# A change to a kernel

A Trainium2 kernel in Tile for eight cores. Each change is traced through the code before it is run; then its result is given, and at the end why.

## The inputs

From the reference program:

~~~python
kernel_name = 'mk_decoder_preln_d1_seqx_r8_658dee'
~~~

The reference program's inputs, by name, type and shape, before any split over the cores:

~~~text
x: bfloat16 [2, 512, 128]
ctx_768: bfloat16 [2, 32, 96]
L0_attn_W_attn: bfloat16 [128, 384]
L0_attn_b_attn: bfloat16 [384]
L0_attn_W_proj: bfloat16 [128, 128]
L0_attn_b_proj: bfloat16 [128]
L0_xattn_Wq: bfloat16 [128, 1024]
L0_xattn_Wk: bfloat16 [96, 1024]
L0_xattn_Wv: bfloat16 [96, 1024]
L0_xattn_Wo: bfloat16 [1024, 128]
L0_xattn_bo: bfloat16 [128]
L0_ffn_router_w: bfloat16 [8, 128]
L0_ffn_gate_w: bfloat16 [8, 352, 128]
L0_ffn_up_w: bfloat16 [8, 352, 128]
L0_ffn_down_w: bfloat16 [8, 128, 352]
~~~

## The kernel

This version passes the check below.

~~~python
import math
from concourse import mybir
import concourse.bass as bass
F32 = mybir.dt.float32
F32R = mybir.dt.float32r
F16 = mybir.dt.float16
BF = mybir.dt.bfloat16
U32 = mybir.dt.uint32
ACT = mybir.ActivationFunctionType
ALU = mybir.AluOpType
AX = mybir.AxisListType
EPS = 1e-5
RS8 = 8.0 ** -0.5
def input_shard_spec():
    eight = ("core_a", "core_b", "hbm")
    four = ("core_b", "hbm")
    return {
        "x": ("core_a", None, None),
        "ctx_768": ("core_a", None, None),
        "L0_xattn_Wq": (None, four),
        "L0_xattn_Wk": (None, four),
        "L0_xattn_Wv": (None, four),
        "L0_xattn_Wo": (four, None),
        "L0_ffn_gate_w": (eight, None, None),
        "L0_ffn_up_w": (eight, None, None),
        "L0_ffn_down_w": (eight, None, None),
    }
def kernel(tc, ins, outs):
    nc = tc.nc
    E = mybir.EngineType
    with tc.sbuf_pool(name="sb", bufs=1) as sb, tc.psum_pool(name="psM", bufs=3) as psM, \
            tc.psum_pool(name="psW", bufs=1) as psW:
        with tc.manual_schedule(engines={E.PE, E.DVE, E.Activation, E.Pool, E.SP}):
            body(tc, nc, ins, outs[0], sb, psM, psW)
def body(tc, nc, ins, out, sb, psM, psW):
    V, S, G, T = nc.vector, nc.scalar, nc.gpsimd, nc.tensor
    D = nc.sync
    x = ins["x"][0]
    groups = [list(range(8))]
    WT = 1088
    AB = 272
    def t(name, shape, dt):
        return sb.tile(shape, dt, name=name)
    def pm(shape, dt, name):
        return psM.tile(shape, dt, name=name, tag="m")
    wqkv = t("wqkv", [128, 384], BF)
    D.dma_start(out=wqkv[:], in_=ins["L0_attn_W_attn"][:, :])
    S.preload_act_table_set("natural_log_exp_and_others")
    pid_a = S.partition_id()
    pid_v = V.partition_id()
    xo4 = t("xo4", [128, 4, 128], BF)
    D.dma_start(out=xo4[:], in_=x.rearrange("(p j) d -> p j d", j=4))
    xo = t("xo", [128, 1, 128], BF)
    xk = t("xk", [128, 4, 128], BF)
    D.dma_start(out=xk[:, 0:2, :], in_=x[0:256, :].rearrange("(k p) d -> p k d", k=2))
    D.dma_start(out=xk[:, 2:4, :], in_=x[256:512, :].rearrange("(k p) d -> p k d", k=2))
    brow = t("brow", [1, 640], BF)
    D.dma_start(out=brow[:, 0:384], in_=ins["L0_attn_b_attn"][None, :])
    ctx = t("ctx", [32, 96], BF)
    D.dma_start(out=ctx[:], in_=ins["ctx_768"][0])
    rw = t("rw", [8, 128], BF)
    D.dma_start(out=rw[:], in_=ins["L0_ffn_router_w"][:, :])
    cwq = t("cwq", [128, 256], BF)
    D.dma_start(out=cwq[:], in_=ins["L0_xattn_Wq"][:, :])
    cwk = t("cwk", [96, 256], BF)
    D.dma_start(out=cwk[:], in_=ins["L0_xattn_Wk"][:, :])
    cwv = t("cwv", [96, 256], BF)
    D.dma_start(out=cwv[:], in_=ins["L0_xattn_Wv"][:, :])
    cwo = t("cwo", [128, 2, 128], BF)
    D.dma_start(out=cwo[:], in_=ins["L0_xattn_Wo"].rearrange("(c p) f -> p c f", c=2))
    gn = t("gn", [88, 4, 128], BF)
    un = t("un", [88, 4, 128], BF)
    dn = t("dn", [128, 352], BF)
    D.dma_start(out=gn[:], in_=ins["L0_ffn_gate_w"][0].rearrange("(c p) h -> p c h", c=4))
    D.dma_start(out=un[:], in_=ins["L0_ffn_up_w"][0].rearrange("(c p) h -> p c h", c=4))
    D.dma_start(out=dn[:], in_=ins["L0_ffn_down_w"][0])
    wp = t("wp", [128, 128], BF)
    D.dma_start(out=wp[:], in_=ins["L0_attn_W_proj"][:, :])
    D.dma_start(out=brow[:, 384:512], in_=ins["L0_attn_b_proj"][None, :])
    D.dma_start(out=brow[:, 512:640], in_=ins["L0_xattn_bo"][None, :])
    bq, bv, bp, bo = brow[:, 0:128], brow[:, 256:384], brow[:, 384:512], brow[:, 512:640]
    idf = t("idf", [128, 128], F32)
    G.memset(idf[:], 0.0)
    G.affine_select(out=idf[:], in_=idf[:], compare_op=ALU.not_equal, fill=1.0, base=0,
                    pattern=[[-1, 128]], channel_multiplier=1)
    zb = t("zb", [128, 512], BF)
    G.memset(zb[:], 0.0)
    m3 = t("m3", [128, 4, 4], F32)
    G.memset(m3[:], 1.0)
    G.affine_select(out=m3[:], in_=m3[:], compare_op=ALU.is_ge, fill=0.0, base=0,
                    pattern=[[-8, 4], [-32, 4]], channel_multiplier=1)
    G.affine_select(out=m3[:], in_=m3[:], compare_op=ALU.is_ge, fill=0.0, base=7,
                    pattern=[[8, 4], [32, 4]], channel_multiplier=-1)
    mall = t("mall", [128, 4, 32], BF)
    G.memset(mall[:], 1.0)
    G.affine_select(out=mall[:], in_=mall[:], compare_op=ALU.is_ge, fill=0.0, base=0,
                    pattern=[[1, 4], [4, 32]], channel_multiplier=-1)
    iot = t("iot", [128, 8], F32)
    G.iota(iot[:], pattern=[[1, 8]], base=0, channel_multiplier=0, allow_small_or_imprecise_dtypes=True)
    kvd = t("kvd", [128, 4, 64], F16)
    G.memset(kvd[:], 0.0)
    wt = t("wt", [128, WT], BF)
    G.memset(wt[96:128, 960:1088], 0.0)
    pid_g = G.partition_id()
    mj = t("mj", [128, 1, 32], BF)
    G.tensor_copy(mj[:], mall[:, bass.ds(pid_g % 4, 1), :])
    cst = t("cst", [128, 2], F32)
    V.memset(cst[:, 0:1], EPS)
    V.memset(cst[:, 1:2], math.log(RS8))
    eps, lrs = cst[:, 0:1], cst[:, 1:2]
    onesr = t("onesr", [1, 128], BF)
    V.memset(onesr[:], 1.0)
    idb = t("idb", [128, 128], BF)
    idh = t("idh", [128, 128], F16)
    idr = t("idr", [128, 128], F32R)
    cm = t("cm", [128, 128], BF)
    V.tensor_copy(idb[:], idf[:])
    V.tensor_scalar(out=cm[:], in0=idf[:], scalar1=-1.0 / 128, scalar2=None, op0=ALU.add)
    P = [t(f"P{kb}", [128, 16, 128], BF) for kb in range(4)]
    V.memset(P[1][:, :, 0:32], 0.0)
    msk = t("msk", [128, 4], F32)
    V.tensor_reduce(out=msk[:], in_=m3[:], op=ALU.add, axis=AX.X)
    V.tensor_copy(idr[:], idf[:])
    V.tensor_copy(idh[:], idf[:])
    vh = t("vh", [128, 4, 16, 9], F16)
    V.memset(vh[:, :, :, 8:9], 1.0)
    G.memset(P[2][:, :, 0:64], 0.0)
    G.memset(P[3][:, :, 0:96], 0.0)
    wb = psW.tile([128, 512], F32, name="wb", tag="wb")
    def warm(n, w=512):
        for _ in range(n):
            T.matmul(wb[:, 0:w], lhsT=zb[:, 0:128], rhs=zb[:, 0:w], start=True, stop=True)
    st = t("st", [128, 5, 6], F32)
    mv = t("mv", [128, 5, 2], F32)
    lnv = t("lnv", [128, 5], F32)
    rsq = t("rsq", [128, 1], F32)
    rk8 = t("rk8", [128, 4], F32)
    rk = t("rk", [128, 4], F32)
    xT = t("xT", [128, 512], F32R)
    xoT = t("xoT", [128, 128], F32R)
    wc = t("wc", [128, 384], F32R)
    kT = t("kT", [128, 512], F32R)
    qr = t("qr", [128, 128], F32R)
    qz = t("qz", [128, 4, 128], F32R)
    pw0 = pm([128, 256], F32, "pw0")
    pw1 = pm([128, 128], F32, "pw1")
    pxo = pm([128, 128], BF, "pxo")
    with tc.psum_pool(name="psE", bufs=4) as psE:
        def pe(shape, dt, name):
            return psE.tile(shape, dt, name=name, tag="e")
        warm(3)
        T.matmul(pw1[:], lhsT=cm[:], rhs=wqkv[:, 0:128], start=True, stop=True)
        T.matmul(pw0[:], lhsT=cm[:], rhs=wqkv[:, 128:384], start=True, stop=True)
        S.copy(xo[:], xo4[:, bass.ds(pid_a % 4, 1), :])
        V.bn_stats(st[:, 4, :], xo4[:, bass.ds(pid_v % 4, 1), :].rearrange("p a d -> p (a d)"))
        V.tensor_copy(wc[:, 0:128], pw1[:])
        V.bn_aggr(mv[:, 4, :], st[:, 4, :])
        V.tensor_copy(wc[:, 128:256], pw0[:, 0:128])
        pxt = [pe([128, 2, 128], BF, f"pxt{a}") for a in range(2)]
        warm(3, 128)
        T.transpose(pxo[:], xo[:, 0, :], idb[:])
        for a in range(2):
            for b in range(2):
                T.transpose(pxt[a][:, b, :], xk[:, 2 * a + b, :], idb[:])
        S.copy(xoT[:], pxo[:])
        S.activation(out=lnv[:, 4:5], in_=mv[:, 4, 1:2], func=ACT.Ln, bias=eps)
        S.activation(out=rsq[:], in_=lnv[:, 4:5], func=ACT.Exp, scale=-0.5)
        S.copy(xT[:, 0:256], pxt[0][:].rearrange("p a b -> p (a b)"))
        S.copy(xT[:, 256:512], pxt[1][:].rearrange("p a b -> p (a b)"))
        for kb in range(4):
            V.bn_stats(st[:, kb, :], xk[:, kb, :])
        pk = [pe([128, 256], F32, f"pk{a}") for a in range(2)]
        pqr = pm([128, 128], F32, "pqr")
        pq = pe([128, 1, 128], F32, "pq")
        warm(2, 128)
        T.matmul(pqr[:], lhsT=xoT[:], rhs=wc[:, 0:128], start=True, stop=True)
        T.matmul(pq[:, 0, :], lhsT=bq, rhs=onesr[:], start=True, stop=False)
        warm(1, 256)
        T.matmul(pk[0][:], lhsT=wc[:, 128:256], rhs=xT[:, 0:256], start=True, stop=True)
        V.tensor_scalar(out=qr[:], in0=pqr[:], scalar1=rsq[:], scalar2=None, op0=ALU.mult)
        for kb in range(4):
            V.bn_aggr(mv[:, kb, :], st[:, kb, :])
        S.copy(kT[:, 0:256], pk[0][:])
        warm(1, 128)
        T.matmul(pq[:, 0, :], lhsT=qr[:], rhs=idr[:], start=False, stop=True)
        T.matmul(pk[1][:], lhsT=wc[:, 128:256], rhs=xT[:, 256:512], start=True, stop=True)
        warm(2)
        S.activation(out=lnv[:, 0:4], in_=mv[:, 0:4, 1], func=ACT.Ln, bias=eps)
        V.tensor_tensor(out=qz[:], in0=pq[:].to_broadcast([128, 4, 128]),
                        in1=msk[:].rearrange("p (c o) -> p c o", o=1).to_broadcast([128, 4, 128]), op=ALU.mult)
        S.activation(out=rk8[:], in_=lnv[:, 0:4], func=ACT.Exp, scale=-0.5, bias=lrs)
        S.activation(out=rk[:], in_=lnv[:, 0:4], func=ACT.Exp, scale=-0.5)
        V.tensor_copy(kT[:, 256:512], pk[1][:])
        V.tensor_copy(wc[:, 256:384], pw0[:, 128:256])
    ctT = t("ctT", [96, 32], BF)
    cqt = t("cqt", [128, 2, 128], F16)
    rwt = t("rwt", [128, 8], BF)
    rc = t("rc", [128, 8], F32)
    bT = t("bT", [128, 128], F32)
    ab = t("ab", [128, AB], F16)
    bvc = t("bvc", [128, 1], BF)
    boc = t("boc", [128, 1], F32)
    aba = t("aba", [128, 8, AB], F16)
    abo = t("abo", [128, 4, AB], F16)
    wta = t("wta", [128, 8, WT], BF)
    every = t("every", [128, 8, 128], BF)
    def acc(o, lhsT, rhs, start=False):
        T.matmul(o, lhsT=lhsT, rhs=rhs, start=start, stop=False, skip_group_check=True)
    def scores(kb, a):
        nq = 128 - 32 * kb
        ss = psS.tile([128, 2, 512], F32, name=f"ss{kb}{a}", tag="S")
        for r in range(2):
            rr = slice(64 * a + 32 * r, 64 * a + 32 * r + 32)
            T.matmul(ss[:, r, 0:4 * nq], lhsT=kT[rr, 128 * kb:128 * kb + 128], rhs=qz[rr, :, 32 * kb:128],
                     start=True, stop=True)
        S.activation(out=P[kb][:, 8 * a:8 * a + 8, 32 * kb:128].rearrange("p (r c) q -> p r c q", r=2),
                     in_=ss[:, :, 0:4 * nq].rearrange("p r (c q) -> p r c q", c=4), func=ACT.Exp,
                     scale=rk8[:, kb:kb + 1])
    def diag(kb, a, E):
        dg = P[kb][:, 8 * a:8 * a + 8, 32 * kb:32 * kb + 32]
        E.tensor_tensor(out=dg, in0=dg, in1=mj[:].to_broadcast([128, 8, 32]), op=ALU.mult)
    def av(kb, a, first, last):
        for h in range(8 * a, 8 * a + 8):
            T.matmul(pav[:, h, :], lhsT=P[kb][:, h, :], rhs=vh[:, kb, h, :],
                     start=first and h == 0, stop=last, skip_group_check=True)
    seq = [(kb, a) for kb in (1, 0, 2, 3) for a in range(2)]
    with tc.psum_pool(name="psS", bufs=2, reuse_waits="tile") as psS:
        scores(*seq[0])
        diag(*seq[0], G)
        scores(*seq[1])
        diag(*seq[1], G)
        pct = pm([128, 40], BF, "pct")
        T.transpose(pct[0:96, 0:32], ctx[:], idb[0:32, 0:32])
        T.transpose(pct[:, 32:40], rw[:], idb[0:8, 0:8])
        V.tensor_copy(ctT[:], pct[0:96, 0:32])
        V.tensor_copy(rwt[:], pct[:, 32:40])
        pv = pm([128, 4, 16, 8], F32, "pv")
        for kb in range(4):
            T.matmul(pv[:, kb].rearrange("p h d -> p (h d)"), lhsT=xT[:, 128 * kb:128 * kb + 128],
                     rhs=wc[:, 256:384], start=True, stop=True)
        V.tensor_tensor(out=vh[:, :, :, 0:8], in0=pv[:],
                        in1=rk[:].rearrange("p (k a b) -> p k a b", a=1, b=1).to_broadcast([128, 4, 16, 8]),
                        op=ALU.mult)
        pqt = pm([128, 2, 128], F32, "pqt")
        for c in range(2):
            T.matmul(pqt[:, c, :], lhsT=cwq[:, 128 * c:128 * c + 128], rhs=cm[:], start=True, stop=True)
        V.tensor_copy(cqt[:], pqt[:])
        warm(1)
        scores(*seq[2])
        diag(*seq[2], G)
        pkv = pm([128, 4, 32], F32, "pkv")
        for c in range(2):
            T.matmul(pkv[:, c, :], lhsT=cwk[:, 128 * c:128 * c + 128], rhs=ctT[:], start=True, stop=True)
            T.matmul(pkv[:, 2 + c, :], lhsT=cwv[:, 128 * c:128 * c + 128], rhs=ctT[:], start=True, stop=True)
        V.tensor_copy(kvd[0:64, :, 0:32], pkv[0:64, :, :])
        V.tensor_copy(kvd[64:128, :, 32:64], pkv[64:128, :, :])
        pgu = pm([128, 704], BF, "pgu")
        for c in range(4):
            T.transpose(pgu[:, 88 * c:88 * c + 88], gn[:, c, :], idb[0:88, 0:88])
        for c in range(4):
            T.transpose(pgu[:, 352 + 88 * c:440 + 88 * c], un[:, c, :], idb[0:88, 0:88])
        V.tensor_copy(wt[:, 0:704], pgu[:])
        scores(*seq[3])
        diag(*seq[3], G)
        pab = pm([128, 3, 128], F32, "pab")
        for c in range(2):
            T.matmul(pab[:, 2, 64 * c:64 * c + 64], lhsT=cwo[:, c, :], rhs=kvd[:, 2 + c, :], start=True, stop=True)
        for c in range(2):
            T.matmul(pab[:, 0, 64 * c:64 * c + 64], lhsT=cqt[:, c, :], rhs=kvd[:, c, :], start=True, stop=True)
        for c in range(2):
            T.matmul(pab[64 * c:64 * c + 64, 1, :], lhsT=kvd[:, 2 + c, :], rhs=cwo[:, c, :], start=True, stop=True)
        V.tensor_copy(bT[:], pab[:, 2, :])
        V.tensor_scalar(out=ab[:, 0:128], in0=pab[:, 0, :], scalar1=0.125, scalar2=None, op0=ALU.mult)
        V.tensor_copy(ab[:, 128:256], pab[:, 1, :])
        pcol = pm([128, 10], F32, "pcol")
        T.matmul(pcol[:, 0:8], lhsT=cm[:], rhs=rwt[:], start=True, stop=True)
        T.matmul(pcol[:, 8:9], lhsT=bv, rhs=onesr[:, 0:1], start=True, stop=True)
        T.matmul(pcol[:, 9:10], lhsT=bo, rhs=onesr[:, 0:1], start=True, stop=True)
        V.tensor_copy(rc[:], pcol[:, 0:8])
        V.tensor_copy(bvc[:], pcol[:, 8:9])
        V.tensor_copy(boc[:], pcol[:, 9:10])
        bvb = bvc[:].to_broadcast([128, 128])
        pav = pm([128, 16, 9], F32, "pav")
        scores(*seq[4])
        av(*seq[0], True, False)
        warm(1)
        pbr = pm([128, 8], F32, "pbr")
        T.matmul(pbr[:], lhsT=bT[:], rhs=rc[:], start=True, stop=True)
        V.tensor_copy(ab[:, 256:264], pbr[:])
        V.tensor_tensor(out=ab[:, 264:272], in0=pbr[:], in1=ab[:, 256:264], op=ALU.subtract)
        pdn = pm([128, 3, 128], BF, "pdn")
        for c, n in ((0, 128), (1, 128), (2, 96)):
            T.transpose(pdn[0:n, c, :], dn[:, 128 * c:128 * c + n], idb[:])
        V.tensor_copy(wt[:, 704:960], pdn[:, 0:2, :].rearrange("p a b -> p (a b)"))
        V.tensor_copy(wt[0:96, 960:1088], pdn[0:96, 2, :])
        scores(*seq[5])
        av(*seq[1], False, False)
        diag(*seq[4], V)
        diag(*seq[5], V)
        scores(*seq[6])
        av(*seq[2], False, False)
        warm(1)
        scores(*seq[7])
        px = pm([128, 128], F32, "px")
        acc(px[:], onesr[:], bp, True)
        acc(px[:], bvb, wp[:])
        acc(px[:], idb[:], xo[:, 0, :])
        pxT = pm([128, 128], F32, "pxT")
        acc(pxT[:], bp, onesr[:], True)
        acc(pxT[:], wp[:], bvb)
        acc(pxT[:], xo[:, 0, :], idb[:])
        av(*seq[3], False, False)
        av(*seq[4], False, False)
        diag(*seq[6], V)
        diag(*seq[7], V)
        warm(1)
        av(*seq[5], False, False)
        av(*seq[6], False, True)
        av(*seq[7], False, True)
        warm(2)
    with tc.collective(replica_groups=groups, shared_outs=[aba[:], wta[:], every[:]], sems=3) as cc, \
            tc.psum_pool(name="psT", bufs=4, reuse_waits="tile") as psT:
        s0, s1, s2 = cc.sems
        cc.remote_dma_broadcast_einops(aba[:], ab[:], remote_sem=s0, repeat="R p f -> S p R f")
        cc.remote_dma_broadcast_einops(wta[:], wt[:], remote_sem=s1, repeat="R p f -> S p R f")
        cc.wait_inc(s0, 16, acquire=[aba[:]])
        cc.wait_inc(s1, 16, acquire=[wta[:]])
        G.tensor_copy(abo[:], aba[:, bass.ds((pid_g // 4) * 4, 4), :])
        def pT(shape, dt, name):
            return psT.tile(shape, dt, name=name, tag="t")
        rl = t("rl", [128, 16, 1], F32)
        V.reciprocal(rl[:], pav[:, :, 8:9])
        af = t("af", [128, 16, 8], F16)
        V.tensor_tensor(out=af[:], in0=pav[:, :, 0:8], in1=rl[:].to_broadcast([128, 16, 8]), op=ALU.mult)
        pat = pT([128, 128], F16, "pat")
        T.transpose(pat[:], af[:].rearrange("p h d -> p (h d)"), idh[:])
        aT = t("aT", [128, 128], F16)
        V.tensor_copy(aT[:], pat[:])
        acc(px[:], aT[:], wp[:])
        acc(pxT[:], wp[:], aT[:])
        def stats(n):
            s6 = t(f"s6{n}", [128, 6], F32)
            m2 = t(f"m2{n}", [128, 2], F32)
            V.bn_stats(s6[:], px[:])
            V.bn_aggr(m2[:], s6[:])
            return m2
        def rstd(n, m2):
            l = t(f"l{n}", [128, 1], F32)
            r = t(f"r{n}", [128, 1], F32)
            S.activation(out=l[:], in_=m2[:, 1:2], func=ACT.Ln, bias=eps)
            S.activation(out=r[:], in_=l[:], func=ACT.Exp, scale=-0.5)
            return r
        x1t = t("x1t", [128, 128], F16)
        S.copy(x1t[:], pxT[:])
        rs2 = rstd(2, stats(2))
        psc = [pT([128, 256], F32, f"psc{a}") for a in range(2)]
        for a in range(2):
            T.matmul(psc[a][:], lhsT=x1t[:], rhs=abo[:, 2 * a:2 * a + 2, 0:128], start=True, stop=True)
        x1f = t("x1f", [128, 128], F32)
        V.tensor_scalar(out=x1f[:], in0=pxT[:], scalar1=boc[:], scalar2=None, op0=ALU.add)
        plg = pm([128, 8], F32, "plg")
        acc(plg[:], x1f[:], rc[:], True)
        acc(px[:], onesr[:], bo)
        acc(pxT[:], bo, onesr[:])
        warm(3)
        cp = t("cp", [128, 16, 32], F32)
        cs = t("cs", [128, 16, 1], F32)
        cr = t("cr", [128, 16, 1], F32)
        cpn = t("cpn", [128, 16, 32], F16)
        hv = [slice(0, 8), slice(8, 16)]
        for a in range(2):
            S.activation(out=cp[:, hv[a], :], in_=psc[a][:].rearrange("p (h k) -> p h k", k=32), func=ACT.Exp,
                         scale=rs2[:])
        for a in range(2):
            V.tensor_reduce(out=cs[:, hv[a], :], in_=cp[:, hv[a], :], op=ALU.add, axis=AX.X)
        for a in range(2):
            V.reciprocal(cr[:, hv[a], :], cs[:, hv[a], :])
        for a in range(2):
            V.tensor_tensor(out=cpn[:, hv[a], :], in0=cp[:, hv[a], :], in1=cr[:, hv[a], :].to_broadcast([128, 8, 32]),
                            op=ALU.mult)
        pt = t("pt", [128, 4, 128], F16)
        for a in range(2):
            ppt = pT([128, 2, 128], F16, f"ppt{a}")
            for c in range(2):
                T.transpose(ppt[:, c, :], cpn[:, 8 * a + 4 * c:8 * a + 4 * c + 4, :].rearrange("p h k -> p (h k)"),
                            idh[:])
            if a == 0:
                S.copy(pt[:, 0:2, :], ppt[:])
            else:
                V.tensor_copy(pt[:, 2:4, :], ppt[:])
        for cs_ in ((0, 1), (2, 3)):
            for c in cs_:
                acc(plg[:], pt[:, c, :], abo[:, c, 256:264])
                acc(plg[:], pt[:, c, :], abo[:, c, 264:272])
            for c in cs_:
                acc(px[:], pt[:, c, :], abo[:, c, 128:256])
            for c in cs_:
                acc(pxT[:], abo[:, c, 128:256], pt[:, c, :])
        warm(3)
        mx8 = t("mx8", [128, 8], F32)
        ix8 = t("ix8", [128, 8], U32)
        ixf = t("ixf", [128, 1], F32)
        mnr = t("mnr", [128, 1], F16)
        em = t("em", [128, 8], F32)
        emr = t("emr", [128, 8], F16)
        x3 = t("x3", [128, 1, 128], F16)
        V.max(mx8[:], plg[:])
        V.max_index(ix8[:], mx8[:], plg[:])
        m3s = stats(3)
        V.tensor_copy(ixf[:], ix8[:, 0:1])
        V.tensor_scalar(out=mnr[:], in0=m3s[:, 0:1], scalar1=-1.0, scalar2=None, op0=ALU.mult)
        rs3 = rstd(3, m3s)
        acc(pxT[:], mnr[:].to_broadcast([128, 128]), idh[:])
        S.copy(x3[:, 0, :], pxT[:])
        V.tensor_scalar(out=emr[:], in0=iot[:], scalar1=ixf[:], scalar2=rs3[:], op0=ALU.is_equal, op1=ALU.mult)
        V.tensor_scalar(out=em[:], in0=iot[:], scalar1=ixf[:], scalar2=None, op0=ALU.is_equal)
        xe = t("xe", [128, 8, 128], F16)
        for i in range(4):
            pmk = pT([128, 2, 128], F32, f"pmk{i}")
            for e in range(2):
                T.matmul(pmk[:, e, :], lhsT=emr[:, 2 * i + e:2 * i + e + 1].to_broadcast([128, 128]), rhs=idh[:],
                         start=True, stop=True)
            V.tensor_tensor(out=xe[:, 2 * i:2 * i + 2, :], in0=pmk[:], in1=x3[:].to_broadcast([128, 2, 128]),
                            op=ALU.mult)
        S.preload_act_table(ACT.Silu)
        pg = pm([128, 3, 128], F32, "pg")
        pu = [psW.tile([128, 512], F32, name="pu0", tag="wb"), pm([128, 512], F32, "pu1"), pT([128, 512], F32, "pu2")]
        py = [pT([128, n, 128], F32, f"py{i}") for i, n in enumerate((4, 3, 1))]
        hs = t("hs", [128, 3, 128], F32)
        hh = t("hh", [128, 3, 128], BF)
        def up(c):
            for e in range(8):
                T.matmul(pu[c][:, 0:128], lhsT=wta[:, e, 352 + 128 * c:480 + 128 * c], rhs=xe[:, e, :],
                         start=e == 0, stop=e == 7)
        def down(c):
            for i, (e, n) in enumerate(((0, 4), (4, 3), (7, 1))):
                T.matmul(py[i][:], lhsT=hh[:, c, :], rhs=wta[:, e:e + n, 704 + 128 * c:832 + 128 * c],
                         start=c == 0, stop=c == 2)
        for e in range(8):
            for c in range(3):
                T.matmul(pg[:, c, :], lhsT=wta[:, e, 128 * c:128 * c + 128], rhs=xe[:, e, :],
                         start=(e == 0 and c == 0), stop=(e == 7), skip_group_check=True)
        for c in range(3):
            S.activation(out=hs[:, c, :], in_=pg[:, c, :], func=ACT.Silu)
        for c in range(3):
            up(c)
            V.tensor_tensor(out=hh[:, c, :], in0=pu[c][:, 0:128], in1=hs[:, c, :], op=ALU.mult)
            if c:
                down(c - 1)
        down(2)
        ym = t("ym", [128, 8, 128], BF)
        emb = em[:].rearrange("p (e o) -> p e o", o=1)
        V.tensor_tensor(out=ym[:, 0:4, :], in0=py[0][:], in1=emb[:, 0:4, :].to_broadcast([128, 4, 128]), op=ALU.mult)
        for e in (4, 5, 6):
            S.activation(out=ym[:, e, :], in_=py[1][:, e - 4, :], func=ACT.Copy, scale=em[:, e:e + 1])
        V.tensor_scalar(out=ym[:, 7, :], in0=py[2][:, 0, :], scalar1=em[:, 7:8], scalar2=None, op0=ALU.mult)
        for e in (4, 0, 1, 2, 3, 5, 7, 6):
            T.matmul(px[:], lhsT=idb[:], rhs=ym[:, e, :], start=False, stop=e == 6, skip_group_check=True)
        mine = t("mine", [128, 128], BF)
        V.tensor_copy(mine[:], px[:])
        cc.remote_dma_broadcast_einops(every[:], mine[:], remote_sem=s2, repeat="R p f -> S p R f")
        cc.wait_inc(s2, 16, acquire=[every[:]])
    D.dma_start(out=out.rearrange("b (p r) f -> p b (r f)", r=4),
                in_=every[:].rearrange("p (b r) f -> p b (r f)", b=2))
~~~

## The check

Each version is built for the chip and then run in the instruction-level simulator with its race detector on. The run must end, and the outputs must be finite and agree with the reference within bounds. A version can fail by a data race, a semaphore race, a deadlock, NaN or inf, wrong values, a read of memory that it has not written, or a refusal by the build. The simulator fills memory that was never written with NaN and refuses most reads of bytes that still belong to an earlier tile. Tile gives a tile its slot at its first write; tiles of one tag take their slots in the order in which the code first writes them, while other ready work may be reordered; a deadlock over slots is found when the kernel is built. The race detector takes semaphore waits and drains, with what follows from them, as order. Queue order serves between TensorE's matmuls and transposes, except in the row-tile case below; on another engine it does not order a compute instruction's write after an earlier compute instruction's read, whatever the distance. It also counts as data races, when nothing orders them, two engines on one PSUM bank and 32-partition quadrant, reads included; two matmuls from different row tiles of one tiling mode into one bank and quadrant; and two Pool instructions in which different Q7 cores both read or both write the same 16 partitions, the cores being counted from each operand's start partition. A wait on an engine's compute instruction covers its earlier compute instructions. Most reads of SBUF or PSUM bytes last written under another tensor's name are refused, padding included.

## Change 1, to the kernel above

~~~diff
--- before.py
+++ after.py
@@ -6,11 +6,13 @@
 F16 = mybir.dt.float16
 BF = mybir.dt.bfloat16
 U32 = mybir.dt.uint32
+I32 = mybir.dt.int32
 ACT = mybir.ActivationFunctionType
 ALU = mybir.AluOpType
 AX = mybir.AxisListType
 EPS = 1e-5
 RS8 = 8.0 ** -0.5
+SAFE = 75.0
 def input_shard_spec():
     eight = ("core_a", "core_b", "hbm")
     four = ("core_b", "hbm")
@@ -34,6 +36,7 @@
             body(tc, nc, ins, outs[0], sb, psM, psW)
 def body(tc, nc, ins, out, sb, psM, psW):
     V, S, G, T = nc.vector, nc.scalar, nc.gpsimd, nc.tensor
+    E = mybir.EngineType
     D = nc.sync
     x = ins["x"][0]
     groups = [list(range(8))]
@@ -95,6 +98,10 @@
     G.memset(mall[:], 1.0)
     G.affine_select(out=mall[:], in_=mall[:], compare_op=ALU.is_ge, fill=0.0, base=0,
                     pattern=[[1, 4], [4, 32]], channel_multiplier=-1)
+    blk = t("blk", [128, 16], BF)
+    G.tensor_copy(blk[:], m3[:].rearrange("p a b -> p (a b)"))
+    onesc = t("onesc", [128, 1], BF)
+    G.memset(onesc[:], 1.0)
     iot = t("iot", [128, 8], F32)
     G.iota(iot[:], pattern=[[1, 8]], base=0, channel_multiplier=0, allow_small_or_imprecise_dtypes=True)
     kvd = t("kvd", [128, 4, 64], F16)
@@ -206,6 +213,13 @@
     every = t("every", [128, 8, 128], BF)
     def acc(o, lhsT, rhs, start=False):
         T.matmul(o, lhsT=lhsT, rhs=rhs, start=start, stop=False, skip_group_check=True)
+    def base(rows, cols):
+        acc(rows[:], onesr[:], bp, True)
+        acc(rows[:], bvc[:].to_broadcast([128, 128]), wp[:])
+        acc(rows[:], idb[:], xo[:, 0, :])
+        acc(cols[:], bp, onesr[:], True)
+        acc(cols[:], wp[:], bvc[:].to_broadcast([128, 128]))
+        acc(cols[:], xo[:, 0, :], idb[:])
     def scores(kb, a):
         nq = 128 - 32 * kb
         ss = psS.tile([128, 2, 512], F32, name=f"ss{kb}{a}", tag="S")
@@ -216,9 +230,9 @@
         S.activation(out=P[kb][:, 8 * a:8 * a + 8, 32 * kb:128].rearrange("p (r c) q -> p r c q", r=2),
                      in_=ss[:, :, 0:4 * nq].rearrange("p r (c q) -> p r c q", c=4), func=ACT.Exp,
                      scale=rk8[:, kb:kb + 1])
-    def diag(kb, a, E):
+    def diag(kb, a, eng):
         dg = P[kb][:, 8 * a:8 * a + 8, 32 * kb:32 * kb + 32]
-        E.tensor_tensor(out=dg, in0=dg, in1=mj[:].to_broadcast([128, 8, 32]), op=ALU.mult)
+        eng.tensor_tensor(out=dg, in0=dg, in1=mj[:].to_broadcast([128, 8, 32]), op=ALU.mult)
     def av(kb, a, first, last):
         for h in range(8 * a, 8 * a + 8):
             T.matmul(pav[:, h, :], lhsT=P[kb][:, h, :], rhs=vh[:, kb, h, :],
@@ -262,6 +276,11 @@
         V.tensor_copy(wt[:, 0:704], pgu[:])
         scores(*seq[3])
         diag(*seq[3], G)
+        k2 = t("k2", [128, 512], BF)
+        q2 = t("q2", [128, 4, 128], BF)
+        kf, qf = kT[:].bitcast(F32), qz[:].bitcast(F32)
+        G.tensor_tensor(out=k2[:], in0=kf, in1=kf, op=ALU.mult)
+        G.tensor_tensor(out=q2[:], in0=qf, in1=qf, op=ALU.mult)
         pab = pm([128, 3, 128], F32, "pab")
         for c in range(2):
             T.matmul(pab[:, 2, 64 * c:64 * c + 64], lhsT=cwo[:, c, :], rhs=kvd[:, 2 + c, :], start=True, stop=True)
@@ -279,7 +298,6 @@
         V.tensor_copy(rc[:], pcol[:, 0:8])
         V.tensor_copy(bvc[:], pcol[:, 8:9])
         V.tensor_copy(boc[:], pcol[:, 9:10])
-        bvb = bvc[:].to_broadcast([128, 128])
         pav = pm([128, 16, 9], F32, "pav")
         scores(*seq[4])
         av(*seq[0], True, False)
@@ -302,13 +320,8 @@
         warm(1)
         scores(*seq[7])
         px = pm([128, 128], F32, "px")
-        acc(px[:], onesr[:], bp, True)
-        acc(px[:], bvb, wp[:])
-        acc(px[:], idb[:], xo[:, 0, :])
         pxT = pm([128, 128], F32, "pxT")
-        acc(pxT[:], bp, onesr[:], True)
-        acc(pxT[:], wp[:], bvb)
-        acc(pxT[:], xo[:, 0, :], idb[:])
+        base(px, pxT)
         av(*seq[3], False, False)
         av(*seq[4], False, False)
         diag(*seq[6], V)
@@ -326,6 +339,8 @@
         cc.wait_inc(s0, 16, acquire=[aba[:]])
         cc.wait_inc(s1, 16, acquire=[wta[:]])
         G.tensor_copy(abo[:], aba[:, bass.ds((pid_g // 4) * 4, 4), :])
+        a2 = t("a2", [128, 4, 128], BF)
+        G.tensor_tensor(out=a2[:], in0=abo[:, :, 0:128], in1=abo[:, :, 0:128], op=ALU.mult)
         def pT(shape, dt, name):
             return psT.tile(shape, dt, name=name, tag="t")
         rl = t("rl", [128, 16, 1], F32)
@@ -338,10 +353,10 @@
         V.tensor_copy(aT[:], pat[:])
         acc(px[:], aT[:], wp[:])
         acc(pxT[:], wp[:], aT[:])
-        def stats(n):
+        def stats(n, src=px):
             s6 = t(f"s6{n}", [128, 6], F32)
             m2 = t(f"m2{n}", [128, 2], F32)
-            V.bn_stats(s6[:], px[:])
+            V.bn_stats(s6[:], src[:])
             V.bn_aggr(m2[:], s6[:])
             return m2
         def rstd(n, m2):
@@ -362,7 +377,14 @@
         acc(plg[:], x1f[:], rc[:], True)
         acc(px[:], onesr[:], bo)
         acc(pxT[:], bo, onesr[:])
-        warm(3)
+        pgd = pm([128, 80], F32, "pgd")
+        for kb in range(4):
+            T.matmul(pgd[:, 16 * kb:16 * kb + 16], lhsT=k2[:, 128 * kb:128 * kb + 128], rhs=blk[:], start=True, stop=True)
+        for c in range(4):
+            T.matmul(pgd[:, 64:80], lhsT=q2[:, c, :], rhs=blk[:], start=c == 0, stop=c == 3)
+        pcd = pT([1, 512], F32, "pcd")
+        T.matmul(pcd[:], lhsT=onesc[:], rhs=a2[:], start=True, stop=True)
+        warm(2)
         cp = t("cp", [128, 16, 32], F32)
         cs = t("cs", [128, 16, 1], F32)
         cr = t("cr", [128, 16, 1], F32)
@@ -397,6 +419,10 @@
             for c in cs_:
                 acc(pxT[:], abo[:, c, 128:256], pt[:, c, :])
         warm(3)
+        gk = t("gk", [128, 4], F32)
+        gcol = t("gcol", [128, 2], BF)
+        g1 = t("g1", [1, 4], F32)
+        okf = t("okf", [1, 1], I32)
         mx8 = t("mx8", [128, 8], F32)
         ix8 = t("ix8", [128, 8], U32)
         ixf = t("ixf", [128, 1], F32)
@@ -423,6 +449,12 @@
             V.tensor_tensor(out=xe[:, 2 * i:2 * i + 2, :], in0=pmk[:], in1=x3[:].to_broadcast([128, 2, 128]),
                             op=ALU.mult)
         S.preload_act_table(ACT.Silu)
+        V.tensor_reduce(out=gk[:], in_=pgd[:, 0:64].rearrange("p (k h) -> p k h", h=16), op=ALU.max, axis=AX.X)
+        V.tensor_reduce(out=gcol[:, 1:2], in_=pgd[:, 64:80], op=ALU.max, axis=AX.X)
+        V.tensor_reduce(out=g1[:, 2:3], in_=pcd[:], op=ALU.max, axis=AX.X)
+        V.tensor_tensor(out=gk[:], in0=gk[:], in1=rk8[:], op=ALU.mult)
+        V.tensor_tensor(out=gk[:], in0=gk[:], in1=rk8[:], op=ALU.mult)
+        V.tensor_reduce(out=gcol[:, 0:1], in_=gk[:], op=ALU.max, axis=AX.X)
         pg = pm([128, 3, 128], F32, "pg")
         pu = [psW.tile([128, 512], F32, name="pu0", tag="wb"), pm([128, 512], F32, "pu1"), pT([128, 512], F32, "pu2")]
         py = [pT([128, n, 128], F32, f"py{i}") for i, n in enumerate((4, 3, 1))]
@@ -442,6 +474,13 @@
                          start=(e == 0 and c == 0), stop=(e == 7), skip_group_check=True)
         for c in range(3):
             S.activation(out=hs[:, c, :], in_=pg[:, c, :], func=ACT.Silu)
+        pgm = pm([1, 2, 128], F32, "pgm")
+        for i in range(2):
+            T.matmul(pgm[:, i, :], lhsT=gcol[:, i:i + 1], rhs=idb[:], start=True, stop=True)
+        V.tensor_reduce(out=g1[:, 0:2], in_=pgm[:], op=ALU.max, axis=AX.X)
+        V.tensor_tensor(out=g1[:, 3:4], in0=g1[:, 0:1], in1=g1[:, 1:2], op=ALU.mult)
+        V.scalar_tensor_tensor(out=g1[:, 3:4], in0=g1[:, 2:3], scalar=128.0, in1=g1[:, 3:4], op0=ALU.mult, op1=ALU.max)
+        V.tensor_scalar(out=okf[:], in0=g1[:, 3:4], scalar1=SAFE * SAFE, scalar2=None, op0=ALU.is_le)
         for c in range(3):
             up(c)
             V.tensor_tensor(out=hh[:, c, :], in0=pu[c][:, 0:128], in1=hs[:, c, :], op=ALU.mult)
@@ -458,6 +497,116 @@
             T.matmul(px[:], lhsT=idb[:], rhs=ym[:, e, :], start=False, stop=e == 6, skip_group_check=True)
         mine = t("mine", [128, 128], BF)
         V.tensor_copy(mine[:], px[:])
+        def exact():
+            S.preload_act_table_set("natural_log_exp_and_others")
+            prk = pT([128, 4, 128], F32, "prk")
+            for kb in range(4):
+                T.matmul(prk[:, kb, :], lhsT=rk8[:, kb:kb + 1].to_broadcast([128, 128]), rhs=idf[:], start=True, stop=True)
+            kn = t("kn", [128, 512], F32R)
+            V.tensor_tensor(out=kn[:], in0=prk[:].rearrange("p a b -> p (a b)"), in1=kf, op=ALU.mult)
+            kio = t("kio", [128, 512], F32)
+            jt = t("jt", [128, 4], F32)
+            jc = t("jc", [128, 1], F32)
+            G.iota(kio[:], pattern=[[1, 512]], base=0, channel_multiplier=-4, allow_small_or_imprecise_dtypes=True)
+            G.iota(jt[:], pattern=[[1, 4]], base=0, channel_multiplier=0, allow_small_or_imprecise_dtypes=True)
+            G.tensor_copy(jc[:], jt[:, bass.ds(pid_g % 4, 1)])
+            V.tensor_scalar(out=kio[:], in0=kio[:], scalar1=jc[:], scalar2=-1e10, op0=ALU.is_gt, op1=ALU.mult)
+            sm = t("sm", [128, 512], F32)
+            mx = t("mx", [128, 16], F32)
+            pe_ = t("pe_", [128, 4, 128], F16)
+            peT = t("peT", [128, 4, 128], F16)
+            pa2 = pm([128, 16, 9], F32, "pa2")
+            for h in range(16):
+                r, c = h // 4, h % 4
+                sx = pT([128, 512], F32, f"sx{h}")
+                T.matmul(sx[:], lhsT=qz[32 * r:32 * r + 32, c, :], rhs=kn[32 * r:32 * r + 32, :], start=True, stop=True)
+                V.tensor_tensor(out=sm[:], in0=sx[:], in1=kio[:], op=ALU.add)
+                V.tensor_reduce(out=mx[:, h:h + 1], in_=sm[:], op=ALU.max, axis=AX.X)
+                V.tensor_scalar(out=mx[:, h:h + 1], in0=mx[:, h:h + 1], scalar1=-1.0, scalar2=None, op0=ALU.mult)
+                S.activation(out=pe_[:].rearrange("p a b -> p (a b)"), in_=sm[:], func=ACT.Exp, bias=mx[:, h:h + 1])
+                pp = pT([128, 4, 128], F16, f"pp{h}")
+                for kb in range(4):
+                    T.transpose(pp[:, kb, :], pe_[:, kb, :], idh[:])
+                V.tensor_copy(peT[:], pp[:])
+                for kb in range(4):
+                    T.matmul(pa2[:, h, :], lhsT=peT[:, kb, :], rhs=vh[:, kb, h, :], start=kb == 0 and h == 0,
+                             stop=kb == 3, skip_group_check=True)
+            V.reciprocal(rl[:], pa2[:, :, 8:9])
+            V.tensor_tensor(out=af[:], in0=pa2[:, :, 0:8], in1=rl[:].to_broadcast([128, 16, 8]), op=ALU.mult)
+            pat2 = pT([128, 128], F16, "pat2")
+            T.transpose(pat2[:], af[:].rearrange("p h d -> p (h d)"), idh[:])
+            V.tensor_copy(aT[:], pat2[:])
+            qx = pm([128, 128], F32, "qx")
+            qxT = pm([128, 128], F32, "qxT")
+            base(qx, qxT)
+            acc(qx[:], aT[:], wp[:])
+            acc(qxT[:], wp[:], aT[:])
+            S.copy(x1t[:], qxT[:])
+            r2 = rstd("r2", stats("r2", qx))
+            sx = pT([128, 512], F32, "sxc")
+            T.matmul(sx[:], lhsT=x1t[:], rhs=abo[:, :, 0:128], start=True, stop=True)
+            V.tensor_scalar(out=sm[:], in0=sx[:], scalar1=r2[:], scalar2=None, op0=ALU.mult)
+            s16 = sm[:].rearrange("p (h k) -> p h k", k=32)
+            m16 = mx[:].rearrange("p (h o) -> p h o", o=1)
+            V.tensor_reduce(out=m16, in_=s16, op=ALU.max, axis=AX.X)
+            V.tensor_tensor(out=s16, in0=s16, in1=m16.to_broadcast([128, 16, 32]), op=ALU.subtract)
+            S.activation(out=cp[:], in_=s16, func=ACT.Exp)
+            V.tensor_reduce(out=cs[:], in_=cp[:], op=ALU.add, axis=AX.X)
+            V.reciprocal(cr[:], cs[:])
+            V.tensor_tensor(out=cpn[:], in0=cp[:], in1=cr[:].to_broadcast([128, 16, 32]), op=ALU.mult)
+            pp = pT([128, 4, 128], F16, "ppc")
+            for c in range(4):
+                T.transpose(pp[:, c, :], cpn[:, 4 * c:4 * c + 4, :].rearrange("p h k -> p (h k)"), idh[:])
+            V.tensor_copy(pt[:], pp[:])
+            V.tensor_scalar(out=x1f[:], in0=qxT[:], scalar1=boc[:], scalar2=None, op0=ALU.add)
+            acc(qx[:], onesr[:], bo)
+            acc(qxT[:], bo, onesr[:])
+            lg2 = pm([128, 8], F32, "lg2")
+            acc(lg2[:], x1f[:], rc[:], True)
+            for c in range(4):
+                acc(lg2[:], pt[:, c, :], abo[:, c, 256:264])
+                acc(lg2[:], pt[:, c, :], abo[:, c, 264:272])
+                acc(qx[:], pt[:, c, :], abo[:, c, 128:256])
+                acc(qxT[:], abo[:, c, 128:256], pt[:, c, :])
+            V.max(mx8[:], lg2[:])
+            V.max_index(ix8[:], mx8[:], lg2[:])
+            V.tensor_copy(ixf[:], ix8[:, 0:1])
+            m3x = stats("r3", qx)
+            r3 = rstd("r3", m3x)
+            V.tensor_scalar(out=mnr[:], in0=m3x[:, 0:1], scalar1=-1.0, scalar2=None, op0=ALU.mult)
+            acc(qxT[:], mnr[:].to_broadcast([128, 128]), idh[:])
+            S.copy(x3[:, 0, :], qxT[:])
+            V.tensor_scalar(out=emr[:], in0=iot[:], scalar1=ixf[:], scalar2=r3[:], op0=ALU.is_equal, op1=ALU.mult)
+            V.tensor_scalar(out=em[:], in0=iot[:], scalar1=ixf[:], scalar2=None, op0=ALU.is_equal)
+            for i in range(2):
+                pk_ = pT([128, 4, 128], F32, f"pk_{i}")
+                for e in range(4):
+                    T.matmul(pk_[:, e, :], lhsT=emr[:, 4 * i + e:4 * i + e + 1].to_broadcast([128, 128]), rhs=idh[:],
+                             start=True, stop=True)
+                V.tensor_tensor(out=xe[:, 4 * i:4 * i + 4, :], in0=pk_[:], in1=x3[:].to_broadcast([128, 4, 128]),
+                                op=ALU.mult)
+            S.preload_act_table(ACT.Silu)
+            for c in range(3):
+                gu = [pT([128, 128], F32, f"gu{c}{k}") for k in range(2)]
+                for k in range(2):
+                    for e in range(8):
+                        o = 352 * k + 128 * c
+                        T.matmul(gu[k][:], lhsT=wta[:, e, o:o + 128], rhs=xe[:, e, :], start=e == 0, stop=e == 7)
+                S.activation(out=hs[:, c, :], in_=gu[0][:], func=ACT.Silu)
+                V.tensor_tensor(out=hh[:, c, :], in0=gu[1][:], in1=hs[:, c, :], op=ALU.mult)
+            for i in range(2):
+                yy = pT([128, 4, 128], F32, f"yy{i}")
+                for c in range(3):
+                    T.matmul(yy[:], lhsT=hh[:, c, :], rhs=wta[:, 4 * i:4 * i + 4, 704 + 128 * c:832 + 128 * c],
+                             start=c == 0, stop=c == 2)
+                V.tensor_tensor(out=ym[:, 4 * i:4 * i + 4, :], in0=yy[:],
+                                in1=emb[:, 4 * i:4 * i + 4, :].to_broadcast([128, 4, 128]), op=ALU.mult)
+            for e in range(8):
+                T.matmul(qx[:], lhsT=idb[:], rhs=ym[:, e, :], start=False, stop=e == 7, skip_group_check=True)
+            V.tensor_copy(mine[:], qx[:])
+        ok = nc.values_load(okf[0:1, 0:1], engines=[E.PE, E.DVE, E.Activation, E.Pool], min_val=0, max_val=1)
+        with tc.If(ok < 1):
+            exact()
         cc.remote_dma_broadcast_einops(every[:], mine[:], remote_sem=s2, repeat="R p f -> S p R f")
         cc.wait_inc(s2, 16, acquire=[every[:]])
     D.dma_start(out=out.rearrange("b (p r) f -> p b (r f)", r=4),
~~~

### Trace

1. The hunks, in order.
- Header and `body`: new `I32`, `SAFE = 75.0`, and a local `E` for engine types.
- Set-up on Pool: `blk` [128,16] BF copied from `m3`, and `onesc` [128,1] BF.
- `base(rows, cols)` wraps six accumulating matmuls. The `diag` parameter becomes `eng`, and `bvb` goes away.
- After `diag(*seq[3], G)`: `k2`, `q2` on Pool from fp32 views of `kT`, `qz`.
- `px`/`pxT` opening: six `acc` lines become `base(px, pxT)`.
- After `abo`: Pool squares 128 columns into `a2`.
- `stats` gets a `src`.
- After the `plg` opening: `pgd` (psM tag "m", [128,80] F32), eight matmuls; `pcd` (psT tag "t", [1,512]), one matmul; `warm(3)` becomes `warm(2)`.
- `gk`, `gcol`, `g1`, `okf` tiles; DVE reductions of `pgd` and `pcd`.
- `pgm` (psM tag "m", [1,2,128]), two matmuls, then DVE work giving `okf`.
- `exact()` under `tc.If(ok < 1)`, after `mine` is first written.

2. Names and small hunks. Does the new `E` collide with `diag`? The parameter is now `eng`, so `G` and `V` still reach `eng.tensor_tensor`, and `E.PE` in `values_load` is the enum. `base` names `bvc` and `bp`. `bvc` is written by `V.tensor_copy(bvc[:], pcol[:, 8:9])` before the call, and `bp` is a slice of the loaded `brow`. The six matmuls are the same as the removed ones, in the same order.

3. Set-up tiles. `m3` is final after its second `affine_select`; its 16 columns flatten to `blk` [128,16]. The copy is Pool to Pool on the same partitions, so each Q7 core reads its own 16. `onesc` is a full memset. Both are written before any PE read.

4. `k2` and `q2`. Who wrote `kT` and `qz`? Columns 0:256 of `kT` come from ScalarE, columns 256:512 from DVE, and `qz` from DVE, all before the scores. `kT[:].bitcast(F32)` is a view of the same tile, so the bytes keep their name. All operands are in SBUF, which the Trainium skill (PSUM page) requires of GpSimd. Shapes are [128,512] and [128,4,128]; they match.

5. `a2`. It reads `abo[:, :, 0:128]`, just written by the preceding Pool copy. Both start at partition 0, so each core reads what it wrote itself; no cross-core read arises. Shape [128,4,128] holds.

6. PSUM budget. psM has 3 slots, psW 1, and psT 4 in the collective stage: eight banks, which is all that the Trainium skill gives per partition. Each tile takes a bank, `pgd` included (320 bytes, padded), so no ninth slot exists.

7. psM "m" slots, walked in first-write order around the new allocation. `pav` is first written by `av(*seq[0], True, False)`. `pbr` and `pdn` follow and are drained by the DVE copies into `ab` and `wt`. Then `px` and `pxT` are opened by `base`. At the end of the psS block the three slots hold `pav`, `px`, `pxT`.

8. In the collective stage `pav` is last read by `V.tensor_tensor(out=af[:], in0=pav[:, :, 0:8], ...)`. `plg` is the next tag "m" tile; `acc(plg[:], x1f[:], rc[:], True)` gives it the slot of `pav`. Slots now: `plg`, `px`, `pxT`.

9. Next comes `pgd = pm([128, 80], F32, "pgd")`, first written by `T.matmul(pgd[:, 16 * kb:16 * kb + 16], lhsT=k2[...], rhs=blk[:], ...)` with kb = 0. Which of the three could have been released by then?
- `px`: later written by `acc(px[:], pt[:, c, :], abo[:, c, 128:256])` and by the `ym` matmuls; last read by `V.tensor_copy(mine[:], px[:])`.
- `pxT`: later written by `acc(pxT[:], abo[:, c, 128:256], pt[:, c, :])` and the `mnr` matmul; last read by `S.copy(x3[:, 0, :], pxT[:])`.
- `plg`: later written by the `acc(plg[:], pt[:, c, :], abo[:, c, 256:264])` lines; last read by `V.max_index(ix8[:], mx8[:], plg[:])`.
All three are live, and each release depends on TensorE matmuls coded after the `pgd` matmul.

10. Can those matmuls run ahead of `pgd`? The whole body is under `tc.manual_schedule(engines={E.PE, E.DVE, E.Activation, E.Pool, E.SP})`, so PE keeps the order as written. The `pgd` matmul waits for `plg` (the earliest possible release). `plg` waits for `max_index`, which waits for the `acc(plg, pt, ...)` matmuls and, before them, the `ppt` transposes. All of these sit behind the `pgd` matmul on PE. This is a closed cycle, on every core and for every input.

11. Does the original avoid it by the same count? There the next "m" tile after `plg` is `pg`, first written after `xe`, so `max_index` and the copy of `pxT` to `x3` already lie before it. Two slots are free, for `pg` and `pu1`. The difference is exactly the early `pgd`. Were the scheduler free to defer `pgd`, `plg` would drain first and the cycle would open; the manual order names PE, so that escape rests on an ordering the code has switched off.

12. `pcd` on psT (4 slots): `pat`, `psc0`, `psc1`, `pcd` fill them. `ppt0` takes the slot of `pat` and `ppt1` that of a `psc`, drained by the Exp. The `pmk` tiles rotate over three slots while `pcd` stays until its reduction, after the `pmk` loop and before `pu2`/`py`. No cycle here. The [1,512] fp32 output is one bank exactly.

13. `pgm` and `okf`: with `px`, `pgd` and `pg` taken, `pgm` needs `pgd` drained, and its reductions are coded earlier. `pu1` then follows `pgm` or `pg`. `gcol` columns are both written before PE reads them; the reductions into BF are max, not add. `g1` columns 0:4 are all written before use.

14. `exact()`: `kn`, `kio`, `jt`, `jc`, `sm`, `mx`, `pe_`, `peT` are each written before read. psM holds at most `pa2`, `qx`, `qxT`, then `lg2` after `pa2` drains; `px` is finished by the `mine` copy. psT has single tiles or pairs. Growth in SBUF is about 12 KiB per partition beside tiles well short of the limit. No earlier build refusal shows in these operands; `values_load`'s own rules are not printed.

15. Weighing. The slot cycle of steps 9 and 10 is certain on every schedule that keeps the written PE order, and it is met when the kernel is built, before any simulated value. Nothing else traced fails. The forecast is a deadlock over the psM slots: `pgd` waits for `plg`, whose remaining matmuls stand behind `pgd`.

Verdict before the run: it deadlocks (chance of passing: 5 in 100).

### Result

The version deadlocked.

~~~text
concourse.bass_interp.DeadlockException: Deadlock detected!
Tile pgd_511 (needed by I-512, InstMatmult from kernel.py::382) is waiting for a slot of tag 'm' of pool 'psM' (bufs=3); all of that tag's slots are held by plg_507, pxT_415, px_414.
If the tiles on a line above must be live at the same time, raise bufs= for their tag or give some of them another tag.
Core 0, ins I-513, InstMatmult from kernel.py::382 deadlocked waiting for instruction I-512, InstMatmult from kernel.py::382 to start in instruction I-513
Core 0, ins I-514, InstMatmult from kernel.py::382 deadlocked waiting for instruction I-512, InstMatmult from kernel.py::382 to start in instruction I-514
Core 0, ins I-516, InstMatmult from kernel.py::384 deadlocked waiting for instruction I-512, InstMatmult from kernel.py::382 to start in instruction I-516
Core 0, ins I-516, InstMatmult from kernel.py::384 deadlocked waiting for instruction I-514, InstMatmult from kernel.py::382 to start in instruction I-516
Core 0, ins I-516, InstMatmult from kernel.py::384 deadlocked waiting for instruction I-513, InstMatmult from kernels/tile_own_3
~~~

## Trying a fix

Steps 9 and 10 found this: the message's `pgd_511`, needed by I-512, waits on tag 'm' (bufs=3) while `plg_507`, `pxT_415` and `px_414` hold it. Drawing `pgd` from psT supplies a slot there and keeps the guard's matmuls where they stand.

~~~diff
--- before.py
+++ after.py
@@ -378,5 +378,5 @@
         acc(px[:], onesr[:], bo)
         acc(pxT[:], bo, onesr[:])
-        pgd = pm([128, 80], F32, "pgd")
+        pgd = pT([128, 80], F32, "pgd")
         for kb in range(4):
             T.matmul(pgd[:, 16 * kb:16 * kb + 16], lhsT=k2[:, 128 * kb:128 * kb + 128], rhs=blk[:], start=True, stop=True)
~~~

`pat`, `psc0`, `psc1` and `pgd` fill psT; `pcd` follows the drained `pat`. Both `ppt` tiles and the four `pmk` tiles then rotate over two slots, and the reductions free the other two before `py` and `pu2`. In psM, `pg` follows `plg`, `pgm` follows `pxT` and `pu1` follows `pgm`. That closes the cycle. The main risk is a second fault behind it, in `values_load` or inside the `tc.If` arm. Chance of passing: 69 in 100.

The patched version passed the check.

The run confirms that the build finds slots and the check passes; the patched version was not run on a chip. The patch cures the fault and keeps every guard matmul. The `pmk` tiles rotate over two slots of psT, not over the three of step 12. The sentence "That closes the cycle" above is worded the wrong way round: the patch removes the cycle. The forecast's "`pu1` follows `pgm`" is not settled, since `pg` may free its slot first. The pass does not show that `exact()` ran on these inputs.

## Why change 1 failed

The deciding rule joins the slot count of a tag to the code's fixed PE order: when all slots of the tag are held, a new tile first written by a matmul can have a slot only if some holder's last access, read or write, neither is nor needs a matmul written after the new tile's first write. The count is `bufs=3` on psM, and the order comes from `tc.manual_schedule` with `E.PE`.

Before the change, the next tag "m" tile after `plg` was `pg`, first written after the last reads of `plg` and `pxT`.

On a chip. The build stops while the instructions are being ordered, so no program exists and nothing reaches a chip.

The trace in hindsight. Steps 8 to 10 decided it. Step 10's doubt, whether `pgd` could be deferred, is settled: it was not.

Step 12's count fits the failing version only. In the patched version `pgd` takes the fourth psT slot and `pcd` follows `pat`. Step 13's "`pgm` needs `pgd` drained" still holds through `gcol`, but `pgd` no longer takes a psM slot.

Step 14's "about 12 KiB per partition" was not itemised; the pass shows that the space sufficed, not that figure. The slot claims of steps 12 to 14 were first put to the test by the patched version.

To carry over. When a change adds a PSUM tile to a full tag under a manual PE order, list the tiles holding its slots at the first write, and check that the last access, read or write, of at least one of them neither is nor needs a matmul written after that first write.
